# A change to a kernel

A Trainium2 kernel in Tile. Each change is traced through the code before it is run; then its result is given, and at the end why.

## The inputs

The reference program's inputs, by name, type and shape:

~~~text
x: float32 [4, 1024, 256]
ctx_1024: float32 [4, 77, 256]
mask_BxS2_bk0: bool [4, 77]
L0_attn_Wq: float32 [128, 256]
L0_attn_bq: float32 [128]
L0_attn_Wk: float32 [128, 256]
L0_attn_bk: float32 [128]
L0_attn_Wv: float32 [128, 256]
L0_attn_bv: float32 [128]
L0_attn_Wo: float32 [256, 128]
L0_attn_bo: float32 [256]
L0_xattn_w_q: float32 [256, 256]
L0_xattn_b_q: float32 [256]
L0_xattn_w_kv: float32 [256, 512]
L0_xattn_b_kv: float32 [512]
L0_xattn_w_out: float32 [256, 256]
L0_xattn_b_out: float32 [256]
L0_ffn_ln_g: float32 [256]
L0_ffn_ln_b: float32 [256]
L0_ffn_w1: float32 [1024, 256]
L0_ffn_w2: float32 [256, 1024]
L1_attn_Wq: float32 [256, 256]
L1_attn_bq: float32 [256]
L1_attn_Wk: float32 [256, 256]
L1_attn_bk: float32 [256]
L1_attn_Wv: float32 [256, 256]
L1_attn_bv: float32 [256]
L1_attn_Wo: float32 [256, 256]
L1_attn_bo: float32 [256]
L1_attn_conv_w: float32 [16, 16, 3]
L1_attn_conv_b: float32 [16]
L1_xattn_ln_x_g: float32 [256]
L1_xattn_ln_x_b: float32 [256]
L1_xattn_ln_l_g: float32 [256]
L1_xattn_ln_l_b: float32 [256]
L1_xattn_q_gamma: float32 [64]
L1_xattn_k_gamma: float32 [64]
L1_xattn_W_q: float32 [256, 256]
L1_xattn_W_kv: float32 [256, 512]
L1_xattn_W_out: float32 [256, 256]
L1_xattn_b_out: float32 [256]
L1_ffn_gate_w: float32 [8, 256]
L1_ffn_w_gate: float32 [8, 256, 352]
L1_ffn_w_up: float32 [8, 256, 352]
L1_ffn_w_down: float32 [8, 352, 256]
L1_ffn_sw_gate: float32 [256, 704]
L1_ffn_sw_up: float32 [256, 704]
L1_ffn_sw_down: float32 [704, 256]
~~~

## The kernel

This version passes the check below. Parts that the changes do not touch are left out, as marked.

~~~python
# ... lines 1 to 4 stand in the diff
from concourse import bass_isa, mybir
from concourse.masks import make_identity
F32 = mybir.dt.float32
BF16 = mybir.dt.bfloat16
I32 = mybir.dt.int32
U8 = mybir.dt.uint8
AF = mybir.ActivationFunctionType
ALU = mybir.AluOpType
AX = mybir.AxisListType
PSUM = bass.MemoryType.PSUM
P = 128
B, S, D = 4, 1024, 256
Z = 77
NTB = S // P
NT = B * NTB
# ... lines 20 to 22 left out
class Net:
# ... lines 24 to 39 left out
    def load(self, pool, name, shape, pattern=None, **sizes):
        t = pool.tile(shape, self.ins[name].dtype, name=f"w_{name}")
        src = self.ins[name]
        self.nc.sync.dma_start(t, src.rearrange(pattern, **sizes) if pattern else src)
        return t
# ... lines 45 to 54 left out
    def stats(self, pool, src, tag):
        nc = self.nc
        n = src.shape[1]
# ... lines 58 to 63 left out
    def normalize(self, dst, src, mv, r):
        for t in range(src.shape[1]):
# ... lines 66 to 68 left out
    def transposed(self, dst, src, ps):
        nc = self.nc
        for t in range(0, src.shape[1], 2):
            pt = ps.tile([P, 2, 2, P], F32, name="pt")
            for c in range(2):
                for k in range(2):
                    nc.tensor.transpose(
                        pt[:, c, k, :], src[:, t + k, c * P : (c + 1) * P], self.ident
                    )
            out = dst[:, :, t * P : (t + 2) * P]
            self.copy(out, pt.rearrange("p c k q -> p c (k q)"))
# ... lines 80 to 86 left out
    def normalized_t(self, b, pool, ps):
        mv, r = self.stats(pool, self.X[b], "x")
        xn = pool.tile([P, NTB, D], F32, name="xn")
        self.normalize(xn, self.X[b], mv, r)
        xnT = pool.tile([P, 2, S], F32, name="xnT")
        self.transposed(xnT, xn, ps)
        return xnT
    def add_row(self, b, row):
        self.nc.gpsimd.tensor_tensor(
            self.X[b], self.X[b], row.unsqueeze(1).to_broadcast([P, NTB, D]), ALU.add
        )
def l0_attn(net):
    tc, nc = net.tc, net.nc
    with ExitStack() as ctx:
        w = ctx.enter_context(tc.tile_pool(name="w1", bufs=1))
        p2 = ctx.enter_context(tc.tile_pool(name="p1_2", bufs=2))
        p3 = ctx.enter_context(tc.tile_pool(name="p1_3", bufs=3))
        ps_s = ctx.enter_context(tc.tile_pool(name="ps1_s", bufs=2, space=PSUM))
        ps_t = ctx.enter_context(tc.tile_pool(name="ps1_t", bufs=2, space=PSUM))
        ps_o = ctx.enter_context(tc.tile_pool(name="ps1_o", bufs=2, space=PSUM))
        wq, wk, wv = (
            net.load(w, f"L0_attn_W{n}T", [P, 2, P], "(c p) h -> p c h", p=P) for n in "qkv"
        )
        wo = net.load(w, "L0_attn_WoT", [P, D])
        bq = net.load(w, "L0_attn_bq", [P, 1])
        bk = net.load(w, "L0_attn_bk", [P, 1])
        bv = net.load_row(w, "L0_attn_bv", P)
        bo = net.load_row(w, "L0_attn_bo", D)
        causal = net.load(w, "c_causal", [P, P])
        scale = float(np.float32(P) ** np.float32(-0.5))
        for b in range(B):
            xnT = net.normalized_t(b, p2, ps_t)
            net.add_row(b, bo)
            qT = p2.tile([P, S], F32, name="qT")
            kT = p2.tile([P, S], F32, name="kT")
            for wt, bias, dst in ((wq, bq, qT), (wk, bk, kT)):
                for n in range(2):
                    cols = bass.ts(n, 512)
                    po = ps_o.tile([P, 512], F32, name="po")
                    for c in range(2):
                        nc.tensor.matmul(
                            po, wt[:, c, :], xnT[:, c, cols], start=(c == 0), stop=(c == 1)
                        )
                    nc.scalar.activation(dst[:, cols], po, AF.Identity, bias=bias)
            v = p2.tile([P, NTB, P], F32, name="v")
            for g in range(2):
                po = ps_o.tile([P, 4, P], F32, name="po")
                for t in range(4):
                    for c in range(2):
                        nc.tensor.matmul(
                            po[:, t, :], xnT[:, c, bass.ts(4 * g + t, P)], wv[:, c, :],
                            start=(c == 0), stop=(c == 1),
                        )
                nc.vector.tensor_tensor(
                    v[:, 4 * g : 4 * g + 4, :], po, bv.unsqueeze(1).to_broadcast([P, 4, P]), ALU.add
                )
            aT = p2.tile([P, S], F32, name="aT")
            rinv = p2.tile([P, NTB], F32, name="rinv")
            for i in range(NTB):
                n = (i + 1) * P
                sc = ps_s.tile([P, S], F32, name="sc")
# ... lines 148 to 157 left out
                pr = p3.tile([P, S], F32, name="pr")
# ... lines 159 to 162 left out
                for j in range(0, i + 1, 4):
                    m = min(4, i + 1 - j)
                    pt = ps_t.tile([P, 4, P], F32, name="pt")
# ... lines 166 to 168 left out
                po = ps_o.tile([P, 512], F32, name="po")
                for j in range(i + 1):
                    nc.tensor.matmul(
                        po[:, :P], v[:, j, :], prT[:, j, :], start=(j == 0), stop=(j == i)
                    )
                net.copy(aT[:, bass.ts(i, P)], po[:, :P])
                py = ps_o.tile([P, 512], F32, name="po")
# ... lines 176 to 180 left out
def l0_xattn(net):
    tc, nc = net.tc, net.nc
    H, dh, R = 16, 16, 4
    with ExitStack() as ctx:
        w = ctx.enter_context(tc.tile_pool(name="w2", bufs=1))
        p1 = ctx.enter_context(tc.tile_pool(name="p2_1", bufs=1))
        p2 = ctx.enter_context(tc.tile_pool(name="p2_2", bufs=2))
        ps_s = ctx.enter_context(tc.tile_pool(name="ps2_s", bufs=2, space=PSUM))
        ps_t = ctx.enter_context(tc.tile_pool(name="ps2_t", bufs=4, space=PSUM))
        wq = net.load(w, "L0_xattn_w_q", [P, 2, D], "(c p) f -> p c f", p=P)
        wkv = net.load(w, "L0_xattn_w_kv", [P, 2, 2 * D], "(c p) f -> p c f", p=P)
        bq = net.load(w, "L0_xattn_b_q", [P, 2])
        bk = net.load(w, "L0_xattn_b_k", [P, 2])
        bv = net.load_row(w, "L0_xattn_b_v", D)
        bo = net.load_row(w, "L0_xattn_b_out", D)
        ctxT = net.load(w, "ctxT", [P, 2, B, Z], "(c p) b z -> p c b z", p=P)
        pair = net.load(w, "c_pair", [P, 2])
        triu = net.load(w, "c_triu", [P, Z])
        sel = net.load(w, "c_sel", [P, 4, Z])
        wo = w.tile([P, 2, D], F32, name="wo")
        rows = net.ins["L0_xattn_w_out"].rearrange("(c r t d) f -> t r d c f", c=2, r=R, t=2)
        for t in range(2):
            for r in range(R):
                at = (t * R + r) * dh
                nc.sync.dma_start(wo[at : at + dh], rows[t, r])
# ... lines 206 to 208 left out
        for c in range(2):
            pt = ps_t.tile([P, 512], F32, name="pt")
# ... lines 211 to 222 left out
        for b in range(B):
            pt = ps_t.tile([P, 512], F32, name="pt")
# ... lines 225 to 236 left out
        def prologue(b):
            qT = p2.tile([P, 2, S], F32, name="qT", bufs=3)
            qTs[b] = qT
            xn = p1.tile([P, NTB, D], F32, name="xn")
            xnT = p1.tile([P, 2, S], F32, name="xnT")
            mv, r = net.stats(p2, net.X[b], "x")
            yield
            def normal(k):
                t = slice(2 * k, 2 * k + 2)
                net.normalize(xn[:, t, :], net.X[b][:, t, :], mv[:, t, :], r[:, t])
            def turn(k):
                t = slice(2 * k, 2 * k + 2)
                net.transposed(xnT[:, :, 2 * k * P : (2 * k + 2) * P], xn[:, t, :], ps_t)
            def query(n, c):
                pt = ps_t.tile([P, 512], F32, name="pt")
                for d in range(2):
                    nc.tensor.matmul(
                        pt, wq[:, d, bass.ts(c, P)], xnT[:, d, bass.ts(n, 512)],
                        start=(d == 0), stop=(d == 1),
                    )
                nc.scalar.activation(
                    qT[:, c, bass.ts(n, 512)], pt, AF.Identity, bias=bq[:, c : c + 1]
                )
            normal(0)
            normal(1)
            yield
            turn(0)
            normal(2)
            yield
            turn(1)
            normal(3)
            net.add_row(b, bo)
            yield
            turn(2)
            query(0, 0)
            yield
            turn(3)
            query(0, 1)
            yield
            query(1, 0)
            yield
            query(1, 1)
        def maxima(u, t, neg):
            b, n = divmod(u, 2)
# ... lines 281 to 283 left out
            for a in range(2):
                sc = ps_s.tile([P, 2, 512], F32, name="sc")
                scs.append(sc)
            for c in range(2):
                for r in range(R):
                    at = slice(32 * r, 32 * r + 32)
                    nc.tensor.matmul(
                        scs[r // 2][:, r % 2, 2 * c * Z : (2 * c + 2) * Z], qT[at, c, q : q + P],
                        kb[at, b, c].rearrange("p t z -> p (t z)"), start=True, stop=True,
                    )
            for a, sc in enumerate(scs):
                s4 = sc[:, :, : 4 * Z].rearrange("p r (j z) -> p r j z", z=Z)
                if q < Z:
                    for r in range(2):
                        nc.vector.tensor_tensor(
                            s4[:, r], s4[:, r], triu.unsqueeze(1).to_broadcast([P, 4, Z]),
# ... lines 300 to 304 left out
            def turned():
                pt = ps_t.tile([P, 512], F32, name="pt")
# ... lines 307 to 309 left out
        def exponentials(u, j, neg):
            b, n = divmod(u, 2)
            c, t = divmod(j, 2)
            cols = bass.ts(n, 512)
            pr = p2.tile([P, R, 512], F32, name="pr")
            scs = [ps_s.tile([P, 2, 512], F32, name="sc") for _ in range(2)]
            for k in range(2):
                for r in range(R):
                    at = slice(32 * r, 32 * r + 32)
                    lhs = kb[at, b, c, t, :] if k == 0 else sel[at, j, :]
                    rhs = qTs[b][at, c, cols] if k == 0 else neg[at, :]
# ... lines 321 to 331 left out
        def weigh(u, j, pr, oT):
            b = u // 2
            c, t = divmod(j, 2)
            po = ps_t.tile([P, 512], F32, name="pt")
            for r in range(R):
                nc.tensor.matmul(
                    po[32 * r : 32 * r + 32, :], v[:Z, b, 8 * c + 2 * r + t, :], pr[:Z, r, :],
                    start=True, stop=True,
                )
            nc.scalar.copy(oT[:, j, :], po)
        def outcome(u, t, oT):
            b, n = divmod(u, 2)
            pt = ps_t.tile([P, 512], F32, name="pt")
# ... lines 345 to 350 left out
            nc.vector.tensor_tensor(
                o.rearrange("p (h d) -> p h d", h=H), p16[:, :, :dh],
                rinv.unsqueeze(2).to_broadcast([P, H, dh]), ALU.mult,
            )
            yield
            pt = ps_t.tile([P, 512], F32, name="pt")
# ... lines 357 to 360 left out
            yield
            py = ps_t.tile([P, 512], F32, name="pt")
# ... lines 363 to 368 left out
        def piece():
            while ahead:
                try:
                    return next(ahead[0])
                except StopIteration:
                    ahead.pop(0)
        with tc.manual_schedule(engines={mybir.EngineType.PE}):
            ahead.append(prologue(0))
# ... lines 377 to 380 left out
            for u in range(-1, U + 2):
                if u % 2 and (u + 1) // 2 + 1 < B:
                    ahead.append(prologue((u + 1) // 2 + 1))
# ... lines 384 to 388 left out
                for s in range(4):
                    turned = maxima(u + 1, s, following) if u + 1 < U else None
                    if weighing:
                        weigh(*weighing.pop())
                    part = outcome(*done.pop(0)) if done else iter(())
                    next(part, None)
                    if 0 <= u < U:
                        weighing.append((u, s, exponentials(u, s, neg), oT))
                    if turned:
                        turned()
                    next(part, None)
                    piece()
                    next(part, None)
# ... lines 402 to 406 left out
class Quantile:
    def __init__(self, net, n, pool, ps, tag):
        nc = net.nc
        self.net, self.n, self.pool, self.ps, self.tag = net, n, pool, ps, tag
        at = np.float32(1.0 - 0.005) * np.float32(n - 1)
        self.lo, hi = int(np.floor(at)), int(np.ceil(at))
        self.w_hi = np.float32(at - np.floor(at))
        self.w_lo = np.float32(1.0) - self.w_hi
# ... lines 415 to 419 left out
    def search(self, chunks, eighth=None):
# ... lines 421 to 428 left out
        for bit in range(30, -1, -1):
# ... lines 430 to 440 left out
            count = pool.tile([P, 1], F32, name=f"count_{tag}", bufs=2)
            nc.vector.tensor_reduce(count, pc, AX.X, ALU.add)
            keep = pool.tile([P, 1], I32, name=f"keep_{tag}", bufs=2)
# ... lines 444 to 510 left out
    nc.vector.tensor_reduce(part, flat, AX.X, ALU.add, apply_absolute_value=True)
# ... lines 512 to 520 left out
def l0_ffn(net):
# ... lines 522 to 524 left out
    with ExitStack() as ctx:
        keep = ctx.enter_context(tc.tile_pool(name="k3", bufs=1))
        ps = ctx.enter_context(tc.tile_pool(name="ps3", bufs=1, space=PSUM))
        hqT = keep.tile([P, 2, B * S], BF16, name="hqT")
        c1 = keep.tile([P, 1], F32, name="c1")
        with ExitStack() as inner:
            pool = inner.enter_context(tc.tile_pool(name="p3a", bufs=1))
            ps_t = inner.enter_context(tc.tile_pool(name="ps3_t", bufs=2, space=PSUM))
# ... lines 533 to 619 left out
        ps_o = ctx.enter_context(tc.tile_pool(name="ps3_o", bufs=2, space=PSUM))
        for n in range(NG):
# ... lines 622 to 626 left out
            for k in range(4):
                po = ps_o.tile([P, D], F32, name="po")
# ... lines 629 to 646 left out
def l1_attn(net):
# ... lines 648 to 651 left out
    with ExitStack() as ctx:
        w = ctx.enter_context(tc.tile_pool(name="w4", bufs=1))
        p1 = ctx.enter_context(tc.tile_pool(name="p4_1", bufs=1))
        p2 = ctx.enter_context(tc.tile_pool(name="p4_2", bufs=2))
        ps_s = ctx.enter_context(tc.tile_pool(name="ps4_s", bufs=3, space=PSUM))
        ps_t = ctx.enter_context(tc.tile_pool(name="ps4_t", bufs=1, space=PSUM))
        ps_o = ctx.enter_context(tc.tile_pool(name="ps4_o", bufs=1, space=PSUM))
# ... lines 659 to 684 left out
        def keys(b):
            xn = p1.tile([P, NTB, D], F32, name="xn")
            net.normalize(xn, net.X[b], mv[:, b], r[:, b * NTB : (b + 1) * NTB])
            xnT = p1.tile([P, 2, S], F32, name="xnT")
# ... lines 689 to 721 left out
        def queries_of(xnT):
            qT = p1.tile([P, 2, S], F32, name="qT")
            for c in range(2):
                sc = ps_s.tile([P, 2, 512], F32, name="sc")
                for n in range(2):
                    for d in range(2):
                        nc.tensor.matmul(
                            sc[:, n, :], wq[:, d, bass.ts(c, P)], xnT[:, d, bass.ts(n, 512)],
                            start=(d == 0), stop=(d == 1),
                        )
                nc.vector.tensor_scalar(
                    qT[:, c, :], sc.rearrange("p n q -> p (n q)"), bq[:, c : c + 1],
                    1.0 / np.sqrt(dh), ALU.add, ALU.mult,
                )
            return qT
        def values(xnT):
            for t in range(0, NTB, 4):
                sc = ps_s.tile([P, 4, D], F32, name="sc")
                for k in range(4):
                    for d in range(2):
                        nc.tensor.matmul(
                            sc[:, k, :], xnT[:, d, bass.ts(t + k, P)], wv[:, d, :],
# ... lines 744 to 750 left out
        def unit(qT, km, h, queries, n, tops):
# ... lines 752 to 764 left out
            nc.vector.tensor_tensor(
                pr, sc, top.unsqueeze(1).to_broadcast([P, KT, Q2]), ALU.subtract
# ... lines 767 to 771 left out
        def weigh(po, prs, g, n):
            for j in range(KT):
                for e in range(4):
                    nc.tensor.matmul(
                        po[32 * e : 32 * e + 32, n, :], v[:, n * KT + j, 4 * g + e, :],
                        prs[e][:, j, :], start=(j == 0), stop=(j == KT - 1),
                    )
        def together(po, tops, out):
# ... lines 780 to 785 left out
            nc.vector.tensor_tensor(fs, po, fs, ALU.mult)
# ... lines 787 to 792 left out
            nc.vector.tensor_tensor(
                df.rearrange("p (j r) -> p j r", r=32), o4,
                rs.unsqueeze(2).to_broadcast([P, Q2 // 32, 32]), ALU.mult,
            )
            nc.vector.transpose(out, df)
        def project_out(b, oT):
            for i in range(NTB):
                py = ps_t.tile([P, 2, 2, P], F32, name="pt").rearrange("p a b q -> p (a b q)")
# ... lines 801 to 807 left out
        with tc.manual_schedule(engines={mybir.EngineType.PE}):
            xnT, kT = keys(0)
            kms = mixed(kT, 0)
            for b in range(B):
                qT = queries_of(xnT)
                tasks.run()
                values(xnT)
                oT = p1.tile([P, G, S], F32, name="oT")
                for g in range(G):
                    for i in range(0, NTB, 2):
                        if g == G - 1 and i == NTB - 2 and b < B - 1:
                            xnT, kT = keys(b + 1)
                        queries = bass.ts(i // 2, Q2)
                        po = ps_o.tile([P, 2, Q2], F32, name="po")
                        tops = p2.tile([P, 2, Q2], F32, name="tops")
                        for n in range(2):
                            prs = []
                            for h in range(4 * g, 4 * g + 4):
                                tasks.tick()
                                prs.append(unit(qT, kms[h, n], h, queries, n, tops))
                            tasks.add(2, lambda po=po, prs=prs, g=g, n=n: weigh(po, prs, g, n))
                        tasks.add(2, lambda po=po, tops=tops, out=oT[:, g, queries]: together(po, tops, out))
# ... lines 830 to 835 left out
def l1_xattn(net, then=None):
    tc, nc = net.tc, net.nc
    H, dh = 4, 64
    NK = S + Z
    with ExitStack() as ctx:
        w = ctx.enter_context(tc.tile_pool(name="w5", bufs=1))
        p1 = ctx.enter_context(tc.tile_pool(name="p5_1", bufs=1))
        p2 = ctx.enter_context(tc.tile_pool(name="p5_2", bufs=2))
        ps_s = ctx.enter_context(tc.tile_pool(name="ps5_s", bufs=1, space=PSUM))
        ps_t = ctx.enter_context(tc.tile_pool(name="ps5_t", bufs=2, space=PSUM))
        ps_o = ctx.enter_context(tc.tile_pool(name="ps5_o", bufs=1, space=PSUM))
        wq = net.load(w, "L1_xattn_W_q", [P, 2, D], "(c p) f -> p c f", p=P)
        wkv = net.load(w, "L1_xattn_W_kv", [P, 2, 2 * D], "(c p) f -> p c f", p=P)
        wo = net.load(w, "L1_xattn_W_out", [P, 2, D], "(c p) f -> p c f", p=P)
        bo = net.load_row(w, "L1_xattn_b_out", D)
        xg = net.load_row(w, "L1_xattn_ln_x_g", D)
# ... lines 852 to 854 left out
        gq = net.load(w, "L1_xattn_q_gamma", [P, 1])
        gk = net.load(w, "L1_xattn_k_gamma", [P, 1])
        nc.vector.tensor_scalar(gq, gq, float(dh) ** -0.5, None, ALU.mult)
        c = net.load(w, "ctx", [Z, B, D], "b z d -> z b d")
        m8 = net.load(w, "mask", [1, B * Z // 4]).bitcast(U8)
# ... lines 860 to 878 left out
        nc.vector.tensor_tensor(c, c, xg[:Z].unsqueeze(1).to_broadcast([Z, B, D]), ALU.mult)
        nc.vector.tensor_tensor(c, c, xb[:Z].unsqueeze(1).to_broadcast([Z, B, D]), ALU.add)
        cT = w.tile([P, 2, B, P], F32, name="cT")
        for d in range(2):
            pt = ps_t.tile([P, 4, P], F32, name="pt")
# ... lines 884 to 886 left out
        def rms(t, n, rows, tag):
            sq = p1.tile([P, NTB, D], F32, name="yT")[:, :n, :]
            nc.gpsimd.tensor_tensor(sq[:rows], t, t, ALU.mult)
            r = p1.tile([P, n, H], F32, name=f"ss_{tag}")
# ... lines 891 to 897 left out
            nc.vector.tensor_tensor(t4, t4, flat.unsqueeze(2).to_broadcast([rows, n * H, dh]), ALU.mult)
        def prologue(b, got):
            mv, r = net.stats(p2, net.X[b], "x")
            y = p1.tile([P, NTB, D], F32, name="y")
# ... lines 902 to 905 left out
            nc.gpsimd.tensor_tensor(y, y, lg.unsqueeze(1).to_broadcast([P, NTB, D]), ALU.mult)
            nc.gpsimd.tensor_tensor(y, y, lb.unsqueeze(1).to_broadcast([P, NTB, D]), ALU.add)
            for _ in range(4):
                yield
            yT = p1.tile([P, 2, S], F32, name="yT")
            for t in range(0, NTB, 2):
                if t % 4 == 0:
                    yield
                pt = ps_t.tile([P, 2, 2, P], F32, name="pt")
# ... lines 915 to 918 left out
            q = p1.tile([P, NTB, D], F32, name="y")
            k = p1.tile([P, NTB, D], F32, name="k")
            v = p2.tile([P, NTB, D], F32, name="v")
            kc = p1.tile([Z, 1, D], F32, name="kc")
            vc = p2.tile([Z, D], F32, name="vc")
            for t in range(NTB):
                if t % 2 == 0:
                    yield
                pk = ps_t.tile([P, 512], F32, name="pt")
                for d in range(2):
                    yt = yT[:, d, bass.ts(t, P)]
                    nc.tensor.matmul(pk, yt, wkv[:, d, :], start=(d == 0), stop=(d == 1))
                nc.scalar.copy(k[:, t, :], pk[:, :D])
                nc.vector.tensor_copy(v[:, t, :], pk[:, D:])
                pq = ps_t.tile([P, 512], F32, name="pt")
# ... lines 934 to 937 left out
            pk = ps_t.tile([P, 512], F32, name="pt")
            for d in range(2):
                nc.tensor.matmul(pk[:Z], cT[:, d, b, :Z], wkv[:, d, :], start=(d == 0), stop=(d == 1))
            nc.scalar.copy(kc[:, 0, :], pk[:Z, :D])
            nc.vector.tensor_copy(vc, pk[:Z, D:])
# ... lines 943 to 945 left out
            qT = p2.tile([P, 2, S], F32, name="qT")
            kT = p2.tile([P, 2, S], F32, name="kT")
            kcT = p2.tile([P, 2, 2, Z], F32, name="kcT")
            nc.gpsimd.memset(kcT, 0.0)
            for _ in range(3):
                yield
            for src, dst, g in ((q, qT, gq), (k, kT, gk)):
                if src is k:
                    yield
                for t in range(0, NTB, 4):
                    for d in range(2):
                        pt = ps_t.tile([P, 4, P], F32, name="pt")
# ... lines 958 to 963 left out
            yield
            for d in range(2):
                pt = ps_t.tile([P, 4, P], F32, name="pt")
# ... lines 967 to 970 left out
            got.append((qT, kT, kcT, v, vc))
        def scores(b, batch, d, i):
            qT, kT, kcT = batch[:3]
            lhsT = qT[:, d, bass.ts(i, P)]
            sc = [ps_s.tile([P, S], F32, name=f"sc{e}") for e in range(2)]
# ... lines 976 to 997 left out
        def exponentials(sc, sx, nb, rs):
            sm = p2.tile([P, 2, 2], F32, name="sm")
            pr = [p2.tile([P, NK], F32, name="pr", bufs=3) for e in range(2)]
            for e in range(2):
                nc.scalar.activation(
                    pr[e][:, :S], sc[e], AF.Exp, bias=nb[:, e : e + 1], accum_out=sm[:, 0, e : e + 1]
                )
            for e in range(2):
                nc.scalar.activation(
                    pr[e][:, S:], sx[:, e, :], AF.Exp, bias=nb[:, e : e + 1],
# ... lines 1008 to 1012 left out
        def turned(pr, prT, cols):
            for e in range(2):
                copy = nc.vector.tensor_copy if e else nc.scalar.copy
                for j in range(0, NTB, 4):
                    pt = ps_t.tile([P, 4, P], F32, name="pt")
# ... lines 1018 to 1020 left out
                if e == 0:
                    yield
            pt = ps_t.tile([P, 4, P], F32, name="pt")
            for e in range(2):
                nc.tensor.transpose(pt[:Z, e, :], pr[e][:, S:NK], net.ident)
            nc.vector.tensor_copy(prT[:Z, :, NTB, cols], pt[:Z, :2, :])
        def weighed(batch, prT, d, rinv, oT):
            v, vc = batch[3:]
            rb = p2.tile([P, 2, 2, dh], F32, name="rb", bufs=1)
            nc.gpsimd.tensor_copy(rb, rinv.unsqueeze(3).to_broadcast([P, 2, 2, dh]))
            po = ps_o.tile([P, 2 * P], F32, name="po")
            for j in range(NTB + 1):
                if j in (2, 4, 6):
                    yield
                if j == 4:
                    pt = ps_t.tile([P, 4, P], F32, name="pt")
# ... lines 1037 to 1042 left out
                for e in range(2):
                    cols = slice((2 * d + e) * dh, (2 * d + e + 1) * dh)
                    out = po[e * dh : (e + 1) * dh, :]
# ... lines 1046 to 1051 left out
            nc.vector.tensor_tensor(oT[:, d, :], po, rt.rearrange("p u q -> p (u q)"), ALU.mult)
        def project_out(b, i, oT):
            for u in range(2):
                yield
                py = ps_t.tile([P, 512], F32, name="pt")
# ... lines 1057 to 1063 left out
        def step(queue, pieces=1):
            for _ in range(pieces):
                while queue:
                    try:
                        next(queue[0])
                        break
                    except StopIteration:
                        queue.pop(0)
        with tc.manual_schedule(engines={mybir.EngineType.PE, mybir.EngineType.Activation}):
            got = []
            for _ in prologue(0, got):
                pass
# ... lines 1076 to 1081 left out
            for b in range(B):
                while ahead:
                    step(ahead)
                batch = got.pop()
                if b < B - 1:
                    ahead.append(prologue(b + 1, got))
                for i in range(0, NTB, 2):
                    oT = p2.tile([P, 2, 2 * P], F32, name="oT")
                    for d in range(2):
                        prT = p2.tile([P, 2, NTB + 1, 2 * P], F32, name="prT")
                        rinv = p2.tile([P, 2, 2], F32, name="rinv", bufs=3)
                        for u in range(2):
# ... lines 1094 to 1101 left out
                            turning.append(turned(pr, prT, bass.ts(u, P)))
                            if u == 1:
                                after.append(weighed(batch, prT, d, rinv, oT))
                                if d == 1:
                                    after.append(project_out(b, i, oT))
# ... lines 1107 to 1110 left out
class Moe:
    E, F, FS, K = 8, 352, 704, 2
    BLOCKS = 2 * NT + E - 1
# ... lines 1114 to 1116 left out
        self.net = net
    def load_shared(self, pool):
        net, nc = self.net, self.net.nc
        whole = self.FS // P * P
        half = self.FS - whole
        self.gate = net.load(pool, "L1_ffn_gate_wT", [P, 2, self.E], "(c p) e -> p c e", p=P)
        self.order = net.load(pool, "c_order", [P, self.E])
# ... lines 1124 to 1130 left out
        self.swd = pool.tile([P, whole // P + 1, D], F32, name="swd")
        src = net.ins["L1_ffn_sw_down"]
        nc.sync.dma_start(
            self.swd[:, : whole // P, :], src[:whole, :].rearrange("(c p) d -> p c d", p=P)
        )
        nc.sync.dma_start(self.swd[half:, whole // P, :], src[whole:, :])
    def load_experts(self, pool):
# ... lines 1138 to 1144 stand in the diff
            for k, name in enumerate(("gate", "up")):
                src = net.ins[f"L1_ffn_w_{name}"][e].rearrange("(c p) f -> p c f", p=P)
                nc.sync.dma_start(self.wgu[:, e, :, k, :], src)
            src = net.ins["L1_ffn_w_down"][e]
            whole = F // P
            nc.sync.dma_start(
                self.wd[:, e, :whole, :], src[: whole * P, :].rearrange("(c p) d -> p c d", p=P)
            )
            nc.sync.dma_start(self.wd[: F - whole * P, e, whole, :], src[whole * P :, :])
    def logits(self, b, xnT, pg):
        for t in range(NTB):
            for c in range(2):
                self.net.nc.tensor.matmul(
                    pg[:, b * NTB + t, :], xnT[:, c, b * S + t * P : b * S + (t + 1) * P],
                    self.gate[:, c, :], start=(c == 0), stop=(c == 1),
                )
    def choose(self, logits, pool, keep):
        nc, E = self.net.nc, self.E
        shape = [P, NT, E]
        def wide(t):
            return t.unsqueeze(2).to_broadcast(shape)
        m = pool.tile([P, NT], F32, name="m")
        p = pool.tile(shape, F32, name="p")
# ... lines 1168 to 1182 stand in the diff
            nc.vector.tensor_tensor(hot, hot, order, ALU.mult)
            nc.vector.tensor_reduce(m, hot, AX.X, ALU.max)
            nc.vector.tensor_tensor(hot, order, wide(m), ALU.is_equal)
# ... lines 1186 to 1198 stand in the diff
        while k < n:
            s = pool.tile([P, n, last], F32, name=f"{name}{k.bit_length() % 2}")
            nc.vector.tensor_tensor(s[:, k:, :], t[:, k:, :], t[:, : n - k, :], ALU.add)
            nc.vector.tensor_copy(s[:, :k, :], t[:, :k, :])
# ... lines 1203 to 1210 stand in the diff
        yield
        flat = "p n e -> p (n e)"
        pp = ps.tile([P, 512], F32, name="po")[:, : NT * E]
        nc.tensor.matmul(pp, self.net.ones, upto.rearrange(flat), start=True, stop=False)
# ... lines 1215 to 1220 stand in the diff
        blocks = pool.tile([P, E, 1], F32, name="blocks")
        nc.vector.tensor_copy(blocks[:, :, 0], whole)
        ends = self.sums(pool, blocks, E, 1, "ends")[:, :, 0]
        begins = pool.tile([P, E], F32, name="begins")
        nc.vector.tensor_tensor(begins, ends, blocks[:, :, 0], ALU.subtract)
        place = pool.tile([P, NT, E], F32, name="place")
        nc.vector.scalar_tensor_tensor(
# ... lines 1228 to 1233 stand in the diff
            nc.vector.tensor_tensor(hots[k], hots[k], place, ALU.mult)
            nc.vector.tensor_reduce(slot[:, k, :], hots[k], AX.X, ALU.add)
        nc.vector.tensor_copy(self.slot, slot)
        part = pool.tile([P, 2, NT], I32, name="part")
        self.row = pool.tile([P, 2, NT], F32, name="row")
        self.block = pool.tile([P, 2, NT], F32, name="block")
        nc.vector.tensor_scalar(part, self.slot, P - 1, None, ALU.bitwise_and)
# ... lines 1241 to 1246 stand in the diff
            nc.vector.scalar_tensor_tensor(
                expert, self.count[:, : self.BLOCKS], ends[:, e : e + 1], expert,
                ALU.is_ge, ALU.add,
            )
# ... lines 1251 to 1276 stand in the diff
        with ExitStack() as ctx:
            w = ctx.enter_context(tc.tile_pool(name="w6b", bufs=1))
            self.load_experts(w)
            p1 = ctx.enter_context(tc.tile_pool(name="p6_1", bufs=1))
            p2 = ctx.enter_context(tc.tile_pool(name="p6_2", bufs=2))
            phase = ctx.enter_context(ExitStack())
            early1 = phase.enter_context(tc.tile_pool(name="p6_e1", bufs=1))
            early = phase.enter_context(tc.tile_pool(name="p6_e", bufs=2))
            late = None
            dram = ctx.enter_context(
                tc.tile_pool(name="dram6", bufs=1, space=bass.MemoryType.DRAM)
            )
            ps_t = ctx.enter_context(tc.tile_pool(name="ps6_t", bufs=2, space=PSUM))
            ps_h = ctx.enter_context(tc.tile_pool(name="ps6_h", bufs=2, space=PSUM))
            ps_o = ctx.enter_context(tc.tile_pool(name="ps6_o", bufs=2, space=PSUM))
            rows = out.rearrange("(b t p) d -> b p t d", b=B, p=P)
            xrows = dram.tile([B * S, D], F32, name="xrows")
            yrows = dram.tile([self.BLOCKS * P, D], F32, name="yrows")
            xnT = p1.tile([P, 2, B * S], F32, name="xnT")
# ... lines 1296 to 1306 stand in the diff
                cols = bass.ts(n, 512)
                g = p2.tile([P, whole + 1, 512], F32, name="g")
                half = P // 2
                def second(k):
                    po = ps_o.tile([P, 512], F32, name="po")
                    for j in range(whole + 1):
                        at = slice(half, P) if j == whole else slice(0, P)
                        nc.tensor.matmul(
                            po[:, :D], g[at, j, bass.ts(k, P)], self.swd[at, j, :],
# ... lines 1316 to 1318 left out
                    nc.vector.tensor_tensor(x, po[:, :D], x, ALU.add)
                for j in range(whole + 1):
                    ph = ps_h.tile([P, 2, 512], F32, name="ph")
                    if j < whole:
                        fs = bass.ts(j, P)
                        for k, wt in enumerate((self.swg, self.swu)):
                            for c in range(2):
                                nc.tensor.matmul(
                                    ph[:, k, :], wt[:, c, fs], xnT[:, c, cols],
# ... lines 1328 to 1331 left out
                    else:
                        for c in range(2):
                            nc.tensor.matmul(
                                ph[:, 0, :], self.sw2[:, c].rearrange("p k f -> p (k f)"),
                                xnT[:, c, cols], start=(c == 0), stop=(c == 1),
                            )
                        top = slice(half, P)
                        nc.scalar.activation(g[top, j, :], ph[:half, 0, :], AF.Silu)
                        nc.vector.tensor_tensor(g[top, j, :], ph[top, 0, :], g[top, j, :], ALU.mult)
                    if before and 1 <= j <= 4:
                        before(j - 1)
# ... lines 1343 to 1358 stand in the diff
                )
                state[j] = dict(x=x)
            def turned(j):
                s = state[j]
                pt = ps_t.tile([P, 512], F32, name="pt")
                for c in range(2):
                    nc.tensor.transpose(pt[:, bass.ts(c, P)], s["x"][:, bass.ts(c, P)], net.ident)
                s["xT"] = late.tile([P, 2, P], F32, name="xgT", bufs=3)
                nc.scalar.copy(s["xT"].rearrange("p c q -> p (c q)"), pt[:, : 2 * P])
            def hidden(j):
                s = state[j]
                s["e"] = nc.values_load(
                    self.expert[0:1, j : j + 1], engines=(mybir.EngineType.PE,),
                    min_val=0, max_val=E - 1,
# ... lines 1373 to 1381 left out
                s["g"] = late.tile([P, F], F32, name="gg", bufs=3)
                nc.scalar.activation(s["g"], ph[:, 0, :F], AF.Silu)
                nc.vector.tensor_tensor(s["g"], ph[:, 1, :F], s["g"], ALU.mult)
            def hidden_turned(j):
                s = state[j]
                pt = ps_t.tile([P, 512], F32, name="pt")
# ... lines 1388 to 1392 left out
                s["gT"] = late.tile([P, FC, P], F32, name="gT", bufs=3)
# ... lines 1394 to 1399 left out
            def outcome(j):
                s = state.pop(j)
                po = ps_o.tile([P, 512], F32, name="po")
                for c in range(FC):
                    m = min(P, F - c * P)
                    nc.tensor.matmul(
                        po[:, :D], s["gT"][:m, c, :],
                        wd[:m, bass.ds(s["e"] * (FC * D) + c * D, D)],
                        start=(c == 0), stop=(c == FC - 1),
                    )
                y = late.tile([P, D], F32, name="y", bufs=4)
                nc.vector.tensor_copy(y, po[:, :D])
                nc.sync.dma_start(yrows[j * P : (j + 1) * P, :], y)
            def combined(n):
# ... lines 1414 to 1420 stand in the diff
                                ap=self.slot[:, k, t : t + 1], axis=0
# ... lines 1422 to 1443 stand in the diff
                for j in range(6):
                    gathered(j)
                for j in range(self.BLOCKS + 3):
                    if j + 6 < self.BLOCKS + 0:
                        gathered(j + 6)
                    if j < self.BLOCKS:
                        turned(j)
                    if 0 <= j - 1 < self.BLOCKS:
                        hidden(j - 1)
                    if 0 <= j - 2 < self.BLOCKS:
# ... lines 1454 to 1467 stand in the diff
                        nc.sync.dma_start(rows[b][:, at, :], net.X[b][:, at, :])
def network(tc, ins, out, phases=range(6)):
    with ExitStack() as ctx:
        const = ctx.enter_context(tc.tile_pool(name="const", bufs=1))
        net = Net(tc, ins, const)
        net.load_x()
# ... lines 1474 to 1491 left out
def arrays_of(inputs):
    a = {k: np.asarray(v) for k, v in inputs.items()}
    d = {"x": a["x"].reshape(B * S, D), "ctx": a["ctx_1024"]}
    d["ctxT"] = a["ctx_1024"].transpose(2, 0, 1)
    d["mask"] = np.ascontiguousarray(a["mask_BxS2_bk0"]).reshape(1, B * Z).view(np.int32)
# ... lines 1497 to 1519 left out
    cw = np.repeat(a["L1_attn_conv_w"].transpose(1, 0, 2), 16, axis=0)
    d["L1_attn_conv_w"] = cw.reshape(2, P, 16, 3).transpose(1, 0, 2, 3)
    for n in "qk":
        d[f"L1_xattn_{n}_gamma"] = np.tile(a[f"L1_xattn_{n}_gamma"], 2).reshape(P, 1)
    d["L1_ffn_gate_wT"] = a["L1_ffn_gate_w"].T
    row, col = np.arange(P)[:, None], np.arange(P)[None, :]
    d["c_causal"] = np.where(col > row, np.float32(NEG), np.float32(0))
    d["c_pair"] = (row // 16 % 2 == np.arange(2)[None, :]).astype(np.float32)
    sel = (row % 32 == np.arange(4)[None, :]).astype(np.float32)
    d["c_sel"] = np.broadcast_to(sel[:, :, None], (P, 4, Z))
    d["c_triu"] = np.where(np.arange(Z)[None, :] >= row, np.float32(1e12), np.float32(0))
# ... lines 1531 to 1537 stand in the diff
    from concourse.bass_utils import run_bass_kernel_spmd
    arrays = arrays_of(inputs)
    nc = bacc.Bacc("TRN2", target_bir_lowering=False, num_devices=1)
    ins = {
        k: nc.dram_tensor(f"in_{k}", v.shape, mybir.dt.from_np(v.dtype), kind="ExternalInput").ap()
        for k, v in arrays.items()
    }
    out = nc.dram_tensor("out_0", (B * S, D), F32, kind="ExternalOutput").ap()
# ... lines 1546 to 1548 left out
    return r.results[0]["out_0"].reshape(B, S, D)
~~~

## The check

Each version is built for the chip and then run in the instruction-level simulator with its race detector on. The run must end, and the outputs must be finite and agree with the reference within bounds. A version can fail by a data race, a semaphore race, a deadlock, NaN or inf, wrong values, a read of memory that it has not written, or a refusal by the build. The simulator fills memory that was never written with NaN and refuses most reads of bytes that still belong to an earlier tile. Tile gives a tile its slot at its first write; tiles of one tag take their slots in the order in which the code first writes them, while other ready work may be reordered; a deadlock over slots is found when the kernel is built. The race detector takes semaphore waits and drains, with what follows from them, as order. Queue order serves between TensorE's matmuls and transposes, except in the row-tile case below; on another engine it does not order a compute instruction's write after an earlier compute instruction's read, whatever the distance. It also counts as data races, when nothing orders them, two engines on one PSUM bank and 32-partition quadrant, reads included; two matmuls from different row tiles of one tiling mode into one bank and quadrant; and two Pool instructions in which different Q7 cores both read or both write the same 16 partitions, the cores being counted from each operand's start partition. A wait on an engine's compute instruction covers its earlier compute instructions. Most reads of SBUF or PSUM bytes last written under another tensor's name are refused, padding included.

## Change 1, to the kernel above

~~~diff
--- before.py
+++ after.py
@@ -1,4 +1,5 @@
 from contextlib import ExitStack
+from itertools import chain
 import numpy as np
 import concourse.bass as bass
 import concourse.tile as tile
@@ -1138,7 +1139,7 @@
         net, nc, E, F = self.net, self.net.nc, self.E, self.F
         self.before = net.load(pool, "c_before", [P, P])
         self.count = net.load(pool, "c_count", [P, P])
-        self.token = net.load(pool, "c_token", [P, NT])
+        self.token = net.load(pool, "c_token", [P, 1])
         self.wgu = pool.tile([P, E, 2, 2, F], F32, name="wgu")
         self.wd = pool.tile([P, E, self.FC, D], F32, name="wd")
         for e in range(E):
@@ -1168,15 +1169,17 @@
         nc.vector.tensor_reduce(m, logits, AX.X, ALU.max)
         nc.vector.tensor_tensor(p, logits, wide(m), ALU.subtract)
         nc.scalar.activation(p, p, AF.Exp)
+        yield
         nc.vector.tensor_reduce(m, p, AX.X, ALU.add)
         nc.vector.reciprocal(m, m)
         nc.vector.tensor_tensor(p, p, wide(m), ALU.mult)
-        hots = []
-        weights = keep.tile([P, 2, NT], F32, name="weights")
+        hots = self.hots = []
+        weights = self.weights = keep.tile([P, 2, NT], F32, name="weights")
         left = pool.tile(shape, F32, name="left")
         nc.vector.tensor_copy(left, p)
         order = self.order.unsqueeze(1).to_broadcast(shape)
         for k in range(2):
+            yield
             hot = pool.tile(shape, F32, name=f"hot{k}")
             nc.vector.tensor_reduce(weights[:, k, :], left, AX.X, ALU.max)
             nc.vector.tensor_tensor(hot, left, wide(weights[:, k, :]), ALU.is_equal)
@@ -1186,13 +1189,13 @@
             hots.append(hot)
             if k == 0:
                 nc.vector.scalar_tensor_tensor(left, hot, -2.0, left, ALU.mult, ALU.add)
+        yield
         nc.vector.tensor_tensor(m, weights[:, 0, :], weights[:, 1, :], ALU.add)
         nc.vector.tensor_scalar(m, m, 1e-20, None, ALU.add)
         nc.vector.reciprocal(m, m)
         nc.vector.tensor_scalar(m, m, 2.5, None, ALU.mult)
         for k in range(2):
             nc.vector.tensor_tensor(weights[:, k, :], weights[:, k, :], m, ALU.mult)
-        return hots, weights
     def sums(self, pool, t, n, last, name):
         nc = self.net.nc
         k = 1
@@ -1203,8 +1206,8 @@
             t = s
             k *= 2
         return t
-    def places(self, hots, pool, keep, ps):
-        nc, E = self.net.nc, self.E
+    def places(self, pool, keep, ps):
+        nc, E, hots = self.net.nc, self.E, self.hots
         chosen = pool.tile([P, NT, E], F32, name="chosen")
         nc.vector.tensor_tensor(chosen, hots[0], hots[1], ALU.add)
         upto = self.sums(pool, chosen, NT, E, "upto")
@@ -1215,6 +1218,7 @@
         nc.tensor.matmul(pp, self.before, chosen.rearrange(flat), start=False, stop=True)
         pn = ps.tile([P, 512], F32, name="po")[:, :E]
         nc.tensor.matmul(pn, self.net.ones, upto[:, NT - 1, :], start=True, stop=True)
+        yield
         whole = pool.tile([P, E], I32, name="whole")
         nc.vector.tensor_scalar(whole, pn, float(P - 1), None, ALU.add)
         nc.vector.tensor_scalar(whole, whole, 7, None, ALU.logical_shift_right)
@@ -1228,6 +1232,7 @@
             place, begins.unsqueeze(1).to_broadcast([P, NT, E]), float(P),
             pp.rearrange("p (n e) -> p n e", e=E), ALU.mult, ALU.add,
         )
+        yield
         self.slot = keep.tile([P, 2, NT], I32, name="slot")
         slot = pool.tile([P, 2, NT], F32, name="fslot")
         for k in range(2):
@@ -1241,6 +1246,7 @@
         nc.vector.tensor_copy(self.row, part)
         nc.vector.tensor_scalar(part, self.slot, 7, None, ALU.logical_shift_right)
         nc.vector.tensor_copy(self.block, part)
+        yield
         expert = pool.tile([P, self.BLOCKS], F32, name="expert")
         nc.vector.memset(expert, 0.0)
         for e in range(E - 1):
@@ -1251,26 +1257,48 @@
         self.expert = keep.tile([P, self.BLOCKS], I32, name="iexpert")
         nc.vector.tensor_copy(self.expert, expert)
     def tokens_of(self, p2, keep, ps):
-        nc, n = self.net.nc, self.BLOCKS
-        pk = ps.tile([P, 512], F32, name="po")[:, :n]
-        for k in range(2):
-            for t in range(NT):
-                if (k * NT + t) % 4 == 0:
-                    yield
-                row = p2.tile([P, P], F32, name="hrow", bufs=4)
-                nc.vector.tensor_scalar(
-                    row, self.count, self.row[:, k, t : t + 1], None, ALU.is_equal
-                )
-                tok = p2.tile([P, n], F32, name="htok", bufs=4)
-                nc.vector.tensor_scalar(
-                    tok, self.count[:, :n], self.block[:, k, t : t + 1],
-                    self.token[:, t : t + 1], ALU.is_equal, ALU.mult,
-                )
+        nc, n, C = self.net.nc, self.BLOCKS, 8
+        pk = ps.tile([P, 512], F32, name="po")[:, : 2 * n]
+        made = []
+        def products(at, row, tok):
+            for t in range(C):
                 nc.tensor.matmul(
-                    pk, row, tok, start=(k + t == 0), stop=(k == 1 and t == NT - 1)
-                )
+                    pk, row[:, t, :], tok[:, t].rearrange("p k n -> p (k n)"),
+                    start=(at + t == 0), stop=(at + t == 2 * NT - 1),
+                )
+        for at in range(0, 2 * NT, C):
+            k, t = divmod(at, NT)
+            hot = p2.tile([P, C, P + 2 * n], BF16, name="xn")
+            row = hot[:, :, :P]
+            nc.vector.tensor_tensor(
+                row, self.count.unsqueeze(1).to_broadcast([P, C, P]),
+                self.row[:, k, t : t + C].unsqueeze(2).to_broadcast([P, C, P]), ALU.is_equal,
+            )
+            yield
+            tok = hot[:, :, P:].rearrange("p t (k n) -> p t k n", k=2)
+            shape = [P, C, n]
+            nc.vector.tensor_tensor(
+                tok[:, :, 1, :], self.count[:, :n].unsqueeze(1).to_broadcast(shape),
+                self.block[:, k, t : t + C].unsqueeze(2).to_broadcast(shape), ALU.is_equal,
+            )
+            nc.vector.tensor_tensor(
+                tok[:, :, 0, :], tok[:, :, 1, :],
+                self.count[:, t : t + C].unsqueeze(2).to_broadcast(shape), ALU.mult,
+            )
+            nc.vector.tensor_scalar(
+                tok[:, :, 1, :], tok[:, :, 1, :], self.token[:, 0:1], None, ALU.mult
+            )
+            if made:
+                products(*made.pop())
+            made.append((at, row, tok))
+            yield
+        products(*made.pop())
+        tokens = p2.tile([P, n], F32, name="ftok", bufs=1)
+        nc.vector.tensor_copy(tokens, pk[:, n:])
         self.tokens = keep.tile([P, n], I32, name="tokens")
-        nc.vector.tensor_copy(self.tokens, pk)
+        nc.vector.scalar_tensor_tensor(
+            self.tokens, pk[:, :n], float(P), tokens, ALU.mult, ALU.add
+        )
     def run(self, out):
         net, nc, tc = self.net, self.net.nc, self.net.tc
         E, F, FC, GU = self.E, self.F, self.FC, self.GU
@@ -1296,11 +1324,16 @@
             def prologue(b):
                 mv, r = net.stats(early, net.X[b], "x")
                 xn = early.tile([P, NTB, D], F32, name="xn")
+                yield
                 net.normalize(xn, net.X[b], mv, r)
                 nc.sync.dma_start(
                     xrows[b * S : (b + 1) * S, :].rearrange("(t p) d -> p t d", p=P), xn
                 )
-                net.transposed(xnT[:, :, b * S : (b + 1) * S], xn, ps_t)
+                for t in range(0, NTB, 2):
+                    yield
+                    at = b * S + t * P
+                    net.transposed(xnT[:, :, at : at + 2 * P], xn[:, t : t + 2, :], ps_t)
+                yield
                 self.logits(b, xnT, logits)
             def shared(n, before):
                 whole = self.FS // P
@@ -1343,16 +1376,16 @@
                     yield
                 got.append(second)
             got = []
-            def all_of(n, between=None):
+            def all_of(n, between=None, pieces=1):
                 before = got.pop() if got else None
                 for _ in shared(n, before):
-                    if between:
+                    for _ in range(pieces if between else 0):
                         next(between, None)
             wgu = self.wgu.rearrange("p e c k f -> p (e c k f)")
             wd = self.wd.rearrange("p e c d -> p (e c d)")
             state = {}
             def gathered(j):
-                x = late.tile([P, D], F32, name="xg", bufs=8)
+                x = late.tile([P, D], F32, name="row", bufs=14)
                 nc.gpsimd.indirect_dma_start(
                     out=x, out_offset=None, in_=xrows,
                     in_offset=bass.IndirectOffsetOnAxis(ap=self.tokens[:, j : j + 1], axis=0),
@@ -1414,7 +1447,7 @@
                 for t in range(4 * n, 4 * n + 4):
                     x = net.X[t // NTB][:, t % NTB, :]
                     for k in range(2):
-                        y = late.tile([P, D], F32, name="yg", bufs=6)
+                        y = late.tile([P, D], F32, name="row", bufs=14)
                         nc.gpsimd.indirect_dma_start(
                             out=y, out_offset=None, in_=yrows,
                             in_offset=bass.IndirectOffsetOnAxis(
@@ -1422,22 +1455,23 @@
                             ),
                         )
                         nc.vector.scalar_tensor_tensor(
-                            x, y, weights[:, k, t : t + 1], x, ALU.mult, ALU.add
+                            x, y, self.weights[:, k, t : t + 1], x, ALU.mult, ALU.add
                         )
-            with tc.manual_schedule(engines={mybir.EngineType.PE}):
+            with tc.manual_schedule(engines={mybir.EngineType.PE, mybir.EngineType.DVE}):
                 pg = ps_o.tile([P, 512], F32, name="po")
                 logits = pg[:, : NT * E].rearrange("p (n e) -> p n e", e=E)
-                for b in range(B):
-                    prologue(b)
-                hots, weights = self.choose(logits, early1, p1)
-                places = self.places(hots, early1, p1, ps_o)
-                next(places)
-                all_of(0)
-                next(places, None)
-                tokens = self.tokens_of(early, p1, ps_o)
+                for _ in prologue(0):
+                    pass
+                others = chain(
+                    *(prologue(b) for b in range(1, B)), self.choose(logits, early1, p1)
+                )
+                all_of(0, others, 4)
+                routing = chain(
+                    others, self.places(early1, p1, ps_o), self.tokens_of(early, p1, ps_o)
+                )
                 for n in range(1, 4):
-                    all_of(n, tokens)
-                for _ in tokens:
+                    all_of(n, routing, 2)
+                for _ in routing:
                     pass
                 phase.close()
                 late = ctx.enter_context(tc.tile_pool(name="p6_l", bufs=1))
@@ -1454,14 +1488,14 @@
                         hidden_turned(j - 2)
                     if 0 <= j - 3 < self.BLOCKS:
                         outcome(j - 3)
-                for n in range(4):
-                    combined(n)
-                for n in range(4, 8):
+                for n, tiles in ((4, ()), (5, (0, 1)), (6, (2, 3)), (7, (4, 5, 6))):
                     all_of(n)
-                    combined(n)
+                    for k in tiles:
+                        combined(k)
                 last = got.pop()
                 for k in range(4):
                     last(k)
+                combined(7)
                 for b in range(B):
                     for n in range(2):
                         at = slice(4 * n, 4 * n + 4)
@@ -1531,7 +1565,7 @@
     d["c_order"] = np.broadcast_to(np.arange(8, 0, -1, dtype=np.float32), (P, 8))
     d["c_before"] = np.where(row < col, np.float32(0), np.float32(-1))
     d["c_count"] = np.broadcast_to(np.arange(P, dtype=np.float32), (P, P))
-    d["c_token"] = (row + P * np.arange(NT)[None, :]).astype(np.float32)
+    d["c_token"] = row.astype(np.float32)
     return {k: np.ascontiguousarray(v) for k, v in d.items()}
 def kernel(**inputs):
     import concourse.bacc as bacc
~~~

### Trace

1. Hunks in order.
- The `chain` import.
- `c_token` goes from [P, NT] to [P, 1].
- `choose` becomes a generator with four yields; `self.hots` and `self.weights` replace the return.
- `places` drops its `hots` argument and gains yields after the `pp`/`pn` matmuls, after `place`, and before `expert`.
- `tokens_of` is rewritten: BF16 one-hots under tag "xn" of `early`, a `pk` of 2n columns, `ftok`.
- `prologue` in `run` becomes a generator with six yields.
- `all_of` gets `pieces`.
- "xg" and "yg" merge into tag "row", bufs=14.
- `combined` reads `self.weights`.
- `manual_schedule` now includes DVE; the driver chains prologues, choose, places and tokens into the shared loops.
- The combine order changes, and the host `c_token` shrinks.

2. `c_token`. The load `net.load(pool, "c_token", [P, 1])` matches host `row.astype(np.float32)`, whose shape is (128, 1). Its only printed use is `self.token[:, 0:1]`. Shapes agree.

3. `tokens_of` values. n = 2*32+8-1 = 71. For at=0, k=0, t=0; for at=24, t=24; for at=32, k=1, t=0; the last at=56 gives k=1, t=24. `row` compares `self.count` with `self.row`, giving 0 or 1. Column group 1 becomes one-hot times p (0..127), group 0 one-hot times the tile number: `self.count[:, t : t + C]` holds t..t+7, at most 31. All are exact in BF16. The product sums one nonzero per filled slot in fp32, and `pk[:, :n]` * 128 + `tokens` equals t*128+p, the token index. Empty slots give 0, a legal index. Group 0 is made from group 1 before group 1 is scaled in place, so the order is right. The values hold.

4. `tokens_of` operands. `pk` takes 142 fp32 columns, under the 512 of a bank. `hot` is 8*270*2 = 4320 B, smaller than the 8192 B of an "xn" tile, so the slot does not grow. `scalar_tensor_tensor` has one PSUM tensor, `pk[:, :n]`, and one SBUF tensor, `tokens`; the Trainium skill's PSUM page allows VectorE at most one PSUM tensor input, and that is met. Start flag: at+t==0 once; stop at 56+7 = 63 = 2*32-1. `made` pops one behind, and the final `products(*made.pop())` does at=56. Legal.

5. Tag "row" with 14 slots. The loop gathers at most about seven ahead, and `turned` reads each. Then `combined` takes y tiles, each read by the next vector instruction. Nothing here needs 14 alive at once.

6. Combine order. The tiles listed are 0,1 / 2,3 / 4,5,6, then `combined(7)` after `last`. `second` adds into X for chunk n while running inside `all_of(n+1)`; by `all_of(7)` chunks up to 6 have been added. Both accumulate into x, so order matters only as a dependency, which Tile tracks. All eight n appear once.

7. How far does `all_of(0, others, 4)` go? `whole = self.FS // P` = 704//128 = 5, so `for j in range(whole + 1)` makes six trips. By line numbers `before(j - 1)` is line 1342 and the `yield` is line 1343, inside the j loop: six yields, 24 calls of `next`. Each prologue has yields: one after `xn`, four in the t loop, one before `self.logits`, six in all. Three prologues give 18; `choose` gives 1+2+1 = 4. That totals 22, so call 23 exhausts `others` and call 24 returns None. xnT is complete, and the readers of `pg` have all been issued. Here `before` is None because `got` is empty, so chunk 0 takes no "po" in this pass.

8. `all_of(1, routing, 2)` and the "po" slots. The pool is `ps_o ... name="ps6_o", bufs=2`, shared by `pg`, `pp`, `pn`, `pk`, the `po` of `second` and, after the routing, the `po` of `outcome`. `before` is now the `second` of chunk 0.
- j=0: no `before`, as 1 <= 0 is false. The yield runs two pieces. The first `next` enters `places`: `chosen`, `upto`, then the old `yield`. The second `next` issues `pp = ps.tile(... name="po")` with two matmuls and `pn = ps.tile(... name="po")` with one, then stops at the new `yield`. `pp` and `pn` now hold both slots. `pg` gave its slot up once `choose` had read it.
- j=1: ph matmuls and their vector multiply, then `before(0)`: `po = ps_o.tile([P, 512], F32, name="po")`, six matmuls, then `nc.vector.tensor_tensor(x, po[:, :D], x, ALU.add)`. Only after that comes the yield and the third `next`.
- Third `next`: `nc.vector.tensor_scalar(whole, pn, ...)`, and at its end the `scalar_tensor_tensor` reading `pp`.

9. Can a slot come free before `before(0)` writes its `po`? The only reader of `pn` is the `whole` instruction; the only reader of `pp` is the `place` instruction. Both are DVE instructions in the third piece. The two earlier tiles of the tag are first written ahead of this `po`, in code order, so it must wait for one of those readers.

10. Can DVE run the `whole` instruction ahead of the add? The changed line is `tc.manual_schedule(engines={mybir.EngineType.PE, mybir.EngineType.DVE})`, so DVE keeps the code's order, as PE already did. The Trainium skill's TensorE page also states VectorE's queue as strict FIFO. The code order is: add of `second(0)`, later `whole`. Cycle: the `po` matmul needs the slot of `pn` or `pp`; that needs `whole` or `place`; both stand behind the add in DVE order; the add needs the `po` matmul. Nothing else frees a slot.

11. Does the passing text show the same cycle? There `next(places)` ran only the sums, `all_of(0)` had no `before`, and `next(places, None)` ran `pp`, `pn` and all their readers in one stretch with no `second` between; DVE was also free to reorder. The added `yield` after `pn`, the interleaving and the DVE entry together make the cycle. A hidden extra yield in `shared` is not visible; lines 1328 to 1331 only have room for the end of a matmul and the activation steps.

12. Remaining place: `pk` holds one "po" slot across later passes, but `second` can use the other one, so that alone is not a cycle. `prologue`'s transposes use `ps_t`, a separate pool.

13. Weighing. Values, operand rules, the "row" tag and the token arithmetic hold on the printed lines. The slot cycle at j=1 of `all_of(1)` needs no unlucky timing: three "po" tiles are wanted at once from two slots, with the freeing readers ordered behind the waiter. It should be found while the kernel is built, ahead of any simulated fault. The forecast is a deadlock; the residual doubt is whether manual order on DVE is as strict as its name and the PE use imply.

Verdict before the run: it deadlocks (chance of passing: 6 in 100).

### Result

The version deadlocked.

~~~text
DeadlockException: Deadlock detected!
Tile po_39494 (needed by I-39495, InstMatmult from kernel.py::1347) is waiting for a slot of tag 'po' (without tag= or offset=, a tile's tag is its name) of pool 'ps6_o' (bufs=2); all of that tag's slots are held by po_39482, po_39485.
If the tiles on a line above must be live at the same time, raise bufs= for their tag or give some of them another tag.
  line 1580, in kernel: with tile.TileContext(nc) as tc:
~~~

## Trying a fix

Steps 8 to 10 found this: `po_39482` and `po_39485` are `pp` and `pn`, filling `ps6_o` (bufs=2); `po_39494` is the tile of `second`. The added `yield` after `pn` is the fault. PSUM's eight banks are taken, so the readers must precede `before(0)`.

~~~diff
--- before.py
+++ after.py
@@ -1219,5 +1219,4 @@
         pn = ps.tile([P, 512], F32, name="po")[:, :E]
         nc.tensor.matmul(pn, self.net.ones, upto[:, NT - 1, :], start=True, stop=True)
-        yield
         whole = pool.tile([P, E], I32, name="whole")
         nc.vector.tensor_scalar(whole, pn, float(P - 1), None, ALU.add)
~~~

The second piece now issues `pp`, `pn`, `whole` and `place` together, so both slots come free through instructions ahead of the add of `second`. Later only `pk` stays live across pieces, which leaves one slot for `second`. The pieces move one call earlier, and no space is added. The remaining risk is a race or wrong value that the deadlock hid; the token arithmetic and the "xn" and "row" releases look sound. Chance of passing: 88 in 100.

The patched version passed the check.

The pass confirms that the patch cures the fault; it confirms none of the other hunks alone, and the patched version was not run on a chip. It gives up one piece boundary: `pp`, `pn`, `whole` and `place` are issued together. "must precede" is too strong: `pp` and `pn` need 256 + 8 of a bank's 512 fp32 columns, so one shared tile should leave `second` a slot with the `yield` kept; that was not run.

## Why change 1 failed

A slot comes free only when its tile's readers have run, and under `manual_schedule` DVE keeps the code's order. The check's text says when a slot is taken, and the message shows both slots held. It names the holders only `po`; the patch, which moves their readers ahead of `second`, bears out that they are `pp` and `pn`. The order of DVE is borne out by the build's refusal, since `whole`, free to pass the add, would release a slot. Before the change, `next(places, None)` issued `pp`, `pn` and their readers with no `second` between them.

On a chip. The build stops while the instructions are being ordered, so no program exists and nothing reaches a chip.

The trace in hindsight. The forecast was right, and by the real cause; steps 8 to 10 decided it. These numbers hold on a recount: six trips at four pieces give 24 calls; 3*6 + 4 = 22 yields, so call 23 exhausts `others`. `hot` is 8*270*2 = 4320 B, and `pk` is 142 columns.

Steps 7 and 11 lean partly on left-out lines of `shared`, and step 10 on an inferred strictness of DVE order. The result settles both doubts as far as this cycle goes, and the patched version passes. That dropping DVE from the manual schedule would avoid the deadlock is not run.

To carry over. When a generator is interleaved with other work and an engine is put under `manual_schedule`, check at each `yield` which tiles of a shared tag still have readers to come. If they hold every slot, and for each of them a reader stands in that engine's order behind an instruction that waits for a further tile of the tag, the build deadlocks.
